# A change to a kernel

A Trainium2 kernel in raw Bass. Each change is traced through the code before it is run; then its result is given, and at the end why.

## The inputs

The reference program's inputs, by name, type and shape:

~~~text
x: float32 [8, 128, 128]
ctx_1024: float32 [8, 120, 128]
L0_attn_Wqkv: float32 [384, 128]
L0_attn_Wg: float32 [16, 128]
L0_attn_bg: float32 [16]
L0_attn_Wb: float32 [16, 128]
L0_attn_bb: float32 [16]
L0_attn_Wout: float32 [128, 128]
L0_xattn_Wq: float32 [128, 128]
L0_xattn_bq: float32 [128]
L0_xattn_Wk: float32 [128, 128]
L0_xattn_bk: float32 [128]
L0_xattn_Wv: float32 [128, 128]
L0_xattn_bv: float32 [128]
L0_xattn_Wo: float32 [128, 128]
L0_xattn_bo: float32 [128]
L0_ffn_W1: float32 [128, 512]
L0_ffn_b1: float32 [512]
L0_ffn_quantum_phases: float32 [512]
L0_ffn_quantum_weights_real: float32 [512]
L0_ffn_quantum_weights_imag: float32 [512]
L0_ffn_W2: float32 [512, 128]
L0_ffn_b2: float32 [128]
L1_attn_W_in: float32 [128, 512]
L1_attn_b_in: float32 [512]
L1_attn_W_x: float32 [256, 32]
L1_attn_b_x: float32 [32]
L1_attn_W_dt: float32 [256, 256]
L1_attn_b_dt: float32 [256]
L1_attn_W_out: float32 [256, 128]
L1_attn_b_out: float32 [128]
L1_attn_A_log: float32 [256, 16]
L1_attn_D_param: float32 [256]
L1_xattn_gamma_media: float32 [128]
L1_xattn_beta_media: float32 [128]
L1_xattn_gamma_lat: float32 [128]
L1_xattn_beta_lat: float32 [128]
L1_xattn_Wq: float32 [128, 1024]
L1_xattn_bq: float32 [1024]
L1_xattn_Wkv: float32 [128, 2048]
L1_xattn_bkv: float32 [2048]
L1_xattn_Wo: float32 [1024, 128]
L1_xattn_bo: float32 [128]
L1_ffn_W_r: float32 [128, 128]
L1_ffn_W_k: float32 [128, 128]
L1_ffn_W_v: float32 [128, 128]
L1_ffn_mu_r: float32 [128]
L1_ffn_mu_k: float32 [128]
~~~

## The kernel

This version passes the check below. Parts that the changes do not touch are left out, as marked.

~~~python
from contextlib import ExitStack
import numpy as np
import concourse.bass as bass
from concourse import mybir
F32 = mybir.dt.float32
BF16 = mybir.dt.bfloat16
ALU = mybir.AluOpType
ACT = mybir.ActivationFunctionType
AX = mybir.AxisListType
P = 128
B, T, D = 8, 128, 128
BT = B * T
HB = B // 2
BANK = 512
H, DH = 16, 8
# ... lines 16 to 18 left out
TC = 120
NM = TC // 16
NK = NM * 16
FF = 512
NF = FF // P
DI = 256
NH = DI // P
# ... lines 26 to 28 left out
EPS = 1e-5
TWO_PI = float(2 * np.pi)
PI_F = float(np.nextafter(np.float32(np.pi), np.float32(0)))
# ... lines 32 to 43 left out
ROWS = ["bo0", "b2", "b_out", "bo1", "g_lat", "be_lat"]
# ... lines 45 to 59 left out
def columns(pack):
    at, out = 0, {}
# ... lines 62 to 65 left out
def decoder(nc, first, x, early, context, fold, late, rows, out):
    with ExitStack() as ctx:
        sems = {}
        def S(name):
            name = RIDES[name][0] if name in RIDES else name
            if name not in sems:
                sems[name] = ctx.enter_context(nc.semaphore(name))
            return sems[name]
# ... lines 74 to 83 left out
        def W(name):
            pack, at, w = where[name]
            return tiles[pack][:, at:at + w]
        row_in = sb("rows_in", [P, len(ROWS), D])
        pick = sb("pick_wide", [3 * 2 * NS, NS, P], BF16)
        ident = W("ident")
# ... lines 90 to 102 left out
        mv = sb("mv", [P, B, 2])
        veps = sb("veps", [P, B])
        rstd = sb("rstd", [P, B])
# ... lines 106 to 109 left out
        mhalf = sb("mhalf", [P, B])
# ... lines 111 to 113 left out
        cmean_rstd = sb("cmean_rstd", [P, B])
        table = sb("table", [P, 1])
        neg_a = sb("neg_a", [P, NH, NS])
        arena = sb("arena", [P, 27000])
# ... lines 118 to 131 stand in the diff
            def __call__(self, n):
                self.at += n
                assert self.at <= arena.shape[1], self.at
                return arena[:, self.at - n:self.at]
        def bank(k, n=1):
            return ps[:, k * BANK:(k + n) * BANK]
# ... lines 138 to 141 left out
        A = Arena()
        qkvt = A(B * (3 * D + 2 * H)).rearrange("p (n b h) -> p n b h", b=B, h=H)
        sq = A(2 * DH * P).rearrange("p (n b h) -> p n b h", b=B, h=H)
        end = A.at
        A.at = 0
        sub_t = A(NC * 2 * DH * C)
        solved = A.at
        A.at = 0
        u_terms = A(2 * C * DH * (DH + 1)).rearrange("p (n i t j) -> p n i t j", n=2, t=C, i=DH)
        s_terms = A(2 * DH * DH * (C + 1)).rearrange("p (n i j t) -> p n i j t", n=2, i=DH, j=DH)
        A.at = max(A.at, solved)
# ... lines 153 to 156 left out
        A.at = end
        norm2 = [bank(5)[:, 0:T], bank(4)[:, 2 * T:3 * T]]
        inv = A(2 * T)
        K = A(T * DH).rearrange("p (t j) -> p t j", j=DH)
        Q = A(T * DH).rearrange("p (t j) -> p t j", j=DH)
# ... lines 162 to 173 left out
        NR = NC // 2
# ... lines 175 to 178 left out
        osb, ot = K.rearrange("p t j -> p (t j)"), Q.rearrange("p t j -> p (t j)")
        otT = arena[:, turned_at:turned_at + BT]
# ... lines 181 to 190 left out
        A = Arena()
        s2_q = A(BT)
        s2_max, s2_den, s2_rden = A(B * H), A(B * H), A(B * H)
        s2_e, s2_p = A(B * NK), A(B * NK)
        s2_pT, s2_oT = A(BT), A(BT)
        s3_banks = (0, 4, 6, 2)
        s3_th, s3_n, s3_sin, s3_cf, s3_bias = (sb(f"s3_{name}", [P, n * NF])[:] for name, n in
                                               (("th", 2), ("n", 2), ("sin", 2), ("cf", 1), ("bias", 1)))
        A = Arena()
# ... lines 200 to 202 left out
        dtu = A(NH * BT).rearrange("p (n t) -> p n t", n=NH)
# ... lines 204 to 218 left out
        s3_ang = arena[:, hist_at:hist_at + NF * BT].rearrange("p (n t) -> p n t", n=NF)
# ... lines 220 to 286 left out
        def _(sp):
# ... lines 288 to 294 left out
            sp.dma_start(row_in[:], rows.partition_broadcast(P)).then_inc(S("rows_in"), 16)
# ... lines 296 to 309 left out
        def _(ve):
# ... lines 311 to 315 left out
                ve.wait_ge(S("vector_step"), count[0])
            def then(ins):
                step(ins)
                join()
# ... lines 320 to 325 stand in the diff
                ts(veps[:, g * HB:(g + 1) * HB], mv[:, g * HB:(g + 1) * HB, 1], EPS, None, ALU.add).then_inc(S("var"), 1)
            def latent_variance(g):
                h = slice(g * HB, (g + 1) * HB)
                ts(lat_rstd[:, h], mv[:, h, 1], 1 + EPS, EPS * EPS, ALU.mult, ALU.add)
            def landing(g, k):
                rows = bank(k).rearrange("p (b c) -> p b c", b=HB)
                return {g * HB + i: rows[:, i] for i in range(HB)}
            def add_residual(n, g, acc):
                h = slice(g * HB, (g + 1) * HB)
                ve.wait_ge(S("residual"), 2 * (n - 2) + g + 1)
                ve.wait_ge(S("projected"), (n - 1) * B + (g + 1) * HB)
                then(tt(xrow[:, n % 2, h], acc.rearrange("p (b c) -> p b c", b=HB), xres[:, h], ALU.add))
            def sbuf_rows(n):
                return {b: xrow[:, n % 2, b] for b in range(B)}
            def statistics(batches, src):
                for b in batches:
                    step(nc.vector.bn_stats(stats[:, b], src[b]))
                join()
                for b in batches:
# ... lines 345 to 352 stand in the diff
            for b in range(1, B, 2):
                ve.wait_ge(S("qkv_mm"), b + 1)
                nc.vector.tensor_copy(qkvt[:, :, b], bank(b)[:, 0:3 * D + 2 * H].rearrange("p (n h) -> p n h", h=H)).then_inc(S("qkv_odd"), 1)
                if b == B - 3:
# ... lines 357 to 363 left out
            def floored(n):
                ve.wait_ge(S("square_sum"), n + 1)
                ts(norm2[n], norm2[n], 1e-24, None, ALU.max).then_inc(S("floored"), 1)
# ... lines 367 to 371 left out
            ts(cveps[0:TC], cmv[0:TC, :, 1], EPS, None, ALU.add).then_inc(S("ctx_var"), 1)
# ... lines 373 to 395 left out
            at, rows_k = 0, []
# ... lines 397 to 427 left out
            for c in range(NC):
# ... lines 429 to 433 left out
                if c:
# ... lines 435 to 440 left out
                    for g, h in enumerate(rows_i):
                        half_join(g)
                        nc.vector.tensor_reduce(U[:, c, h], ut[:, h], AX.X, ALU.add).then_inc(S("u_ready"), 1)
                if c + 1 < NC:
# ... lines 445 to 450 left out
                    for g, h in enumerate(rows_i):
                        half_join(g)
                        nc.vector.tensor_reduce(state[:, c + 1, h], st[:, h], AX.X, ALU.add).then_inc(S("state_ready"), 1)
# ... lines 454 to 461 left out
            step(nc.vector.tensor_reduce(parts[:, 0], prod_s[:, :, ring].rearrange("p j c t i -> p (c t) i j"), AX.X, ALU.add))
            join()
            then(nc.vector.tensor_reduce(parts[:, 1], prod_a[:, 0:C, ring].rearrange("p j c t i -> p (c t) i j"), AX.X, ALU.add))
            tt(osb.rearrange("p (i t) -> p t i", i=DH)[:, first * C:], parts[:, 0], parts[:, 1], ALU.add).then_inc(S("osb_last"), 1)
            def key_rows(n):
                ve.wait_ge(S("key0_mm"), n + 1)
                stt(key0[:, n * HB:(n + 1) * HB],
                    bank(n)[:, 0:HB * TC].rearrange("p (b t) -> p b t", b=HB)[:, :, 0:NK], W("bk0"),
                    W("mask_k").unsqueeze(1).to_broadcast([P, HB, NK]), ALU.add, ALU.mult).then_inc(S("key0"), 1)
            def value_rows(n):
                ve.wait_ge(S("val0_mm"), n + 1)
                tt(val0[0:NK, n * HB:(n + 1) * HB], bank(6 + n)[0:NK].rearrange("p (b c) -> p b c", b=HB),
                   W("mask_v")[0:NK].unsqueeze(1).to_broadcast([NK, HB, D]), ALU.mult).then_inc(S("val0"), 1)
            def half(g):
# ... lines 476 to 488 stand in the diff
            value_rows(0)
            value_rows(1)
            def by_head(ap, g):
                return ap[:, g * HB:(g + 1) * HB].unsqueeze(2).to_broadcast([P, HB, NM, H])
            s2m, s2d, s2r = (ap.rearrange("p (b h) -> p b h", h=H) for ap in (s2_max, s2_den, s2_rden))
            s2e, s2p = (ap.rearrange("p (b m h) -> p b m h", b=B, h=H) for ap in (s2_e, s2_p))
            def shifted(g):
                h = slice(g * HB, (g + 1) * HB)
# ... lines 497 to 507 stand in the diff
            normal(1, 1, 3)
            shifted(0)
            probabilities(0)
            shifted(1)
            probabilities(1)
            landed(2, 0, 2)
            normal(2, 0, 2)
            landed(2, 1, 3)
            normal(2, 1, 3)
            def fraction(k):
                ve.wait_ge(S("angle"), 2 * (k + 1))
                if k >= 2:
                    ve.wait_ge(S("fraction"), k - 1)
                whole, turns = s3_t[:, k % 2], s3_ang[:, k]
                then(ts(whole, turns, ROUND, None, ALU.add))
                stt(turns, whole, ROUND, turns, ALU.subtract, ALU.subtract).then_inc(S("fraction"), 1)
            def gate3(k):
                ve.wait_ge(S("sine"), k + 1)
                for m in range(2):
                    f = 2 * (k % 2) + m
                    ang = s3_ang[:, k, m * 512:(m + 1) * 512]
                    stt(ang, ang, s3_cf[:, f:f + 1], bank(s3_banks[k] + m), ALU.mult, ALU.add).then_inc(S("gated"), 1)
            def rectified(k):
                for m in range(2):
                    f = 2 * (k % 2) + m
                    ts(s3_act[1][:, f], s3_ang[:, k, m * 512:(m + 1) * 512], W("b1")[:, f:f + 1], 0.0,
                       ALU.add, ALU.max).then_inc(S("act3_second"), 1)
            def last_fraction(m):
                ve.wait_ge(S("angle"), 7 + m)
                ve.wait_ge(S("fraction"), 2 + m)
                at = slice(m * 512, (m + 1) * 512)
                whole, turns = s3_t[:, 1, at], s3_ang[:, 3, at]
                then(ts(whole, turns, ROUND, None, ALU.add))
                stt(turns, whole, ROUND, turns, ALU.subtract, ALU.subtract).then_inc(S("fraction"), 1)
            fraction(0)
            fraction(1)
            gate3(0)
            gate3(1)
# ... lines 546 to 553 stand in the diff
            rectified(2)
            rectified(3)
            def b_left(g):
                ve.wait_ge(S("xdbl"), g + 1)
                ve.wait_ge(S("bc_high"), g + 1)
                return tt(bc_r[32:64, cols(g)], bc_f[0:32, cols(g)], bc_parts[0:32, cols(g)], ALU.subtract)
            def b_low(g):
                tt(bc_parts[64:96, cols(g)], bc_r[32:64, cols(g)], bc_parts[32:64, cols(g)],
                   ALU.subtract).then_inc(S("bc_parts"), 1)
            h0 = cols(0)
# ... lines 564 to 576 stand in the diff
            then(tt(dtu[:, 0, h0], dt[:, 0, h0], u4[:, 0, h0], ALU.mult))
            def drive_of(q):
                g, n, s = at_step(q)
                ve.wait_ge(S("b_mm"), q + 1)
                if s == 0 and q:
                    ve.wait_ge(S("dtu_ready"), q // NS)
                tt(chain(q), dtu[:, n, cols(g)], chain(q), ALU.mult).then_inc(S("drive"), 1)
            def scan_of(q):
# ... lines 585 to 588 left out
                nc.vector.tensor_tensor_scan(hist[:, q % NBUF], fade[:, q % NFADE], chain(q), 0.0,
                                             ALU.mult, ALU.add).then_inc(S("scan"), 1)
            def gate_turned(m):
                ve.wait_ge(*after("y_back", m + 1))
                ve.wait_ge(S("gz"), m + 1)
                at = cols(m // 2)
                tt(yg[:, m % 2, at], y_back(m), gz[:, m % 2, at], ALU.mult).then_inc(S("y_gated"), 1)
            def variances(g):
# ... lines 597 to 599 left out
                ts(veps[:, h], mv[:, h, 1], EPS, None, ALU.add).then_inc(S("var"), 1)
            def normal4(g):
                norm_finish(4, g, range(g * HB, (g + 1) * HB), sbuf_rows(0), xrow[:, 0])
            def latents(g):
                ve.wait_ge(S("lat_rstd"), g + 1)
                for b in range(g * HB, (g + 1) * HB):
                    ts(kv_lat[:, b], xrow[:, 0, b], mv[:, b, 0:1], lat_rstd[:, b:b + 1], ALU.subtract, ALU.mult).then_inc(S("normed"), 1)
# ... lines 607 to 647 left out
            def add5(b):
# ... lines 649 to 651 left out
                tt(xrow[:, 1, b], out5_bank(b), xres[:, b], ALU.add).then_inc(S("y5_out"), 1)
            def stat5(b):
# ... lines 654 to 656 left out
                for first, last in PARTS:
                    if b == last - 1:
                        ts(veps[:, first:last], mv[:, first:last, 1], EPS, None, ALU.add).then_inc(S("var"), 1)
# ... lines 660 to 669 left out
            def variances6(part):
                first, last = PARTS[part]
                statistics(range(first, last), sbuf_rows(0))
                ts(veps[:, first:last], mv[:, first:last, 1], EPS, None, ALU.add).then_inc(S("var"), 1)
# ... lines 674 to 712 left out
        def _(po):
# ... lines 714 to 719 left out
            def then(ins):
                step(ins)
                join()
            tt, ts = nc.gpsimd.tensor_tensor, nc.gpsimd.tensor_scalar
            nc.gpsimd.memset(low, 0.0).then_inc(S("cleared"), 1)
            nc.gpsimd.memset(att, 0.0).then_inc(S("cleared"), 1)
            nc.gpsimd.memset(mhalf[:], -0.5).then_inc(S("cleared"), 1)
# ... lines 727 to 743 left out
            ts(bgcum, bgcum, -1.0, None, ALU.mult).then_inc(S("decayed"), 1)
# ... lines 745 to 752 left out
            at = 0
# ... lines 754 to 777 left out
            for c in range(NC):
# ... lines 779 to 784 left out
                if c < NC - 1:
                    if c:
                        po.wait_ge(S("u_ready"), 2 * c)
                    else:
# ... lines 789 to 794 stand in the diff
            def residual(n, g, bias):
                h = slice(g * HB, (g + 1) * HB)
                po.wait_ge(S("normed"), normed(n - 1))
                tt(xres[:, h], xrow[:, (n - 1) % 2, h], bias.unsqueeze(1).to_broadcast([P, HB, D]),
                   ALU.add).then_inc(S("residual"), 1)
            def residual_half(n, g, bias):
                h = slice(g * HB, (g + 1) * HB)
                po.wait_ge(S("normed"), normed(n - 1, HB * (g + 1)))
                tt(xres[:, h], xrow[:, (n - 1) % 2, h], bias.unsqueeze(1).to_broadcast([P, HB, D]),
                   ALU.add).then_inc(S("residual"), 1)
            po.wait_ge(S("late_in"), 16)
            step(ts(s3_th[:, 0:NF], W("theta"), 1.0, None, ALU.mult))
            step(ts(s3_th[:, NF:], W("theta"), TWO_PI / 4, None, ALU.add))
            join()
            then(ts(s3_n, s3_th, 1 / TWO_PI, ROUND, ALU.mult, ALU.add))
            then(ts(s3_n, s3_n, ROUND, None, ALU.subtract))
            then(ts(s3_sin, s3_n, 6.28125, None, ALU.mult))
            then(tt(s3_th, s3_th, s3_sin, ALU.subtract))
            then(ts(s3_sin, s3_n, TWO_PI - 6.28125, None, ALU.mult))
            then(tt(s3_th, s3_th, s3_sin, ALU.subtract))
            ts(s3_th, s3_th, PI_F, -PI_F, ALU.min, ALU.max).then_inc(S("theta"), 1)
            po.wait_ge(S("theta"), 1)
            then(ts(s3_bias, W("b1"), 0.1, None, ALU.mult))
            then(tt(s3_bias, s3_bias, s3_th[:, 0:NF], ALU.add))
            ts(s3_bias, s3_bias, 1 / TWO_PI, None, ALU.mult).then_inc(S("theta"), 1)
            po.wait_ge(S("rows_in"), 16)
            power(1, 0)
# ... lines 822 to 827 stand in the diff
            join()
# ... lines 829 to 840 stand in the diff
            residual_half(4, 0, row_in[:, ROWS.index("b_out")])
            def kept_of(m):
                return dtu[:, m % 2, cols(m // 2)]
            def exp_of(m):
# ... lines 845 to 847 left out
            def softplus(m, part):
                if part == 0:
                    po.wait_ge(S("dt_exp"), m + 1)
                    step(ts(kept_of(m), exp_of(m), 1.0, 1.0, ALU.mult, ALU.add))
                if part == 1:
                    join()
                    step(ts(kept_of(m), kept_of(m), 1.0, -1.0, ALU.mult, ALU.add))
                if part == 2:
                    join()
                    step(tt(kept_of(m), exp_of(m), kept_of(m), ALU.subtract))
                if part == 3:
                    join()
                    po.wait_ge(S("dt_relu"), m + 1)
                    step(tt(dt_of(m), dt_of(m), kept_of(m), ALU.add))
                if part == 4:
                    join()
                    po.wait_ge(S("dt_log"), m + 1)
                    tt(dt_of(m), dt_of(m), dt_l[:, m - 1], ALU.add).then_inc(S("dt"), 1)
# ... lines 866 to 869 left out
            def latent_scale(g):
                h = slice(g * HB, (g + 1) * HB)
                po.wait_ge(S("var"), halves(4, g))
                return tt(lat_rstd[:, h], lat_rstd[:, h], mhalf[:, h], ALU.pow)
            def scaled_latents(g, part):
# ... lines 875 to 878 left out
                else:
                    join()
                    tt(kv_lat[:, h], kv_lat[:, h], row_in[:, ROWS.index("be_lat")].unsqueeze(1).to_broadcast([P, HB, D]),
                       ALU.add).then_inc(S("kv_lat"), 1)
            for q in range(NQ - 1):
# ... lines 884 to 891 left out
                if q == 0:
# ... lines 893 to 895 left out
                    po.wait_ge(S("rstd"), halves(3, 1))
                    tt(mean_rstd[:, h], mean_rstd[:, h], rstd[:, h], ALU.mult).then_inc(S("mean_rstd3"), 1)
                if q == NK4 + 9:
                    po.wait_ge(S("fold_bo_sum"), 1)
                    tt(fold_bo[:], fold_bo[:], row_in[:, ROWS.index("bo1")], ALU.add).then_inc(S("fold_bo"), 1)
                if q == NK4 + 5:
# ... lines 902 to 905 left out
                    po.wait_ge(S("rstd"), halves(4, 0))
                    tt(mean_rstd[:, 0:HB], mean_rstd[:, 0:HB], rstd[:, 0:HB], ALU.mult).then_inc(S("mean_rstd"), 1)
# ... lines 908 to 921 left out
            ts(omm[:, 0:1], W("mu_k"), -1.0, 1.0, ALU.mult, ALU.add).then_inc(S("one_minus_mu"), 1)
            ts(omm[:, 1:2], W("mu_r"), -1.0, 1.0, ALU.mult, ALU.add).then_inc(S("one_minus_mu"), 1)
            po.wait_ge(S("one_minus_mu"), 2)
            for n, (w, mu) in enumerate((("w_k", "mu_k"), ("w_r", "mu_r"))):
                ts(w_now[:, n], W(w), W(mu), None, ALU.mult).then_inc(S("w_mixed"), 1)
                ts(w_prev[:, n], W(w), omm[:, n:n + 1], None, ALU.mult).then_inc(S("w_mixed"), 1)
            po.wait_ge(S("seen_used"), NQ)
            nc.gpsimd.memset(xpad[:, :, 0:1], 0.0).then_inc(S("xpad"), 1)
            for n, part in ORDER[ORDER.index((5, 0)):]:
                first, last = PARTS[part]
                po.wait_ge(S("var"), halves(n, part))
                tt(rstd[:, first:last], veps[:, first:last], mhalf[:, first:last], ALU.pow).then_inc(S("rstd"), 1)
        @block.scalar
        def _(ac):
            act = nc.scalar.activation
            tables = [0]
            def table_of(function):
                if tables[0]:
                    ac.wait_ge(S("table"), tables[0])
                act(table[:], ident[:, 0:1], function, bias=float(function == ACT.Ln)).then_inc(S("table"), 1)
                tables[0] += 1
            def columns_out(n, g):
                ac.wait_ge(S("turned"), (n - 1) * B + HB * (g + 1))
                act(xcol[:, g * HB:(g + 1) * HB], turned_bank(n, g).rearrange("p (b t) -> p b t", b=HB),
                    ACT.Copy).then_inc(S("xcol"), 1)
            def squared(b):
                act(sq[:, :, b], qkvt[:, 0:2 * DH, b], ACT.Square).then_inc(S("square"), 1)
            for b in range(0, B, 2):
                ac.wait_ge(S("qkv_mm"), b + 1)
                act(qkvt[:, :, b], bank(b)[:, 0:3 * D + 2 * H].rearrange("p (n h) -> p n h", h=H), ACT.Copy).then_inc(S("qkv_even"), 1)
# ... lines 952 to 971 left out
            act(k_ps, K, ACT.Copy).then_inc(S("k_ps"), 1)
            ac.wait_ge(S("w_start"), 1)
            ac.wait_ge(S("beta_v"), 1)
            act(w_ps[:, own], X[:, own, :, DH:], ACT.Copy).then_inc(S("w_ps"), 1)
            ac.wait_ge(S("late_in"), 16)
            act(pick[:], W("pick")[0:96, 0:NS].unsqueeze(2).to_broadcast([96, NS, P]), ACT.Copy).then_inc(S("pick"), 1)
            for g in range(2):
                ac.wait_ge(S("fold_qk_mm"), 4 * (g + 1))
                act(fold_qk[:, 4 * g:4 * g + 4], bank(6 + g).rearrange("p (h c) -> p h c", h=4), ACT.Copy).then_inc(S("fold_qk"), 1)
            ac.wait_ge(S("ctx_rstd"), 1)
            for b in range(B):
                act(kv_ctx[0:TC, b], kv_ctx[0:TC, b], ACT.Identity, bias=cmean_rstd[0:TC, b:b + 1],
                    scale=crstd[0:TC, b:b + 1]).then_inc(S("ctx_norm"), 1)
            ac.wait_ge(S("low_ready"), 1)
            ac.wait_ge(S("k_end"), 1)
            act(kend_ps, Kend.rearrange("p c t j -> p c j t"), ACT.Copy).then_inc(S("kend_ps"), 1)
            def raw_scores(t):
                k, n = (6, NC * t * (t + 1) // 2) if t < C - 1 else (7, 0)
                ac.wait_ge(S("att_mm"), 1 if t < C - 1 else 2)
                act(att[:, :, t, 0:t + 1], bank(k)[:, n:n + NC * (t + 1)].rearrange("p (c i) -> p c i", i=t + 1),
                    ACT.Copy).then_inc(S("att_raw"), 1)
            ac.wait_ge(S("cleared"), 4)
            ac.wait_ge(S("solved"), 1)
            act(U[:, 0], v_ps[:, 0].rearrange("p t i -> p i t"), ACT.Copy).then_inc(S("u_first"), 1)
            act(X[:, 1:NC - NP, :, 0:DH], v_ps[:, 1:NC - NP], ACT.Copy).then_inc(S("u_first"), 1)
            def outputs_out(g):
                n = (NR - g * NTAIL) * C
                ac.wait_ge(S("o_mm"), NR * (g + 1) - g * NTAIL)
                act(osb.rearrange("p (i t) -> p i t", i=DH)[:, :, g * NR * C:g * NR * C + n],
                    bank(6 + g)[:, 0:n * DH].rearrange("p (t i) -> p i t", i=DH), ACT.Copy).then_inc(S("osb"), 1)
            for c in range(NC - 1):
# ... lines 1003 to 1006 left out
                if c == NC - NP - 1:
                    ac.wait_ge(S("solved_last"), 1)
                    act(w_lent, X[:, lent, :, DH:], ACT.Copy).then_inc(S("w_ps"), 1)
                if c:
                    if c >= 3:
                        ac.wait_ge(S("u_ready"), 2 * (c - 2))
                    act(u_terms[:, c % 2, :, :, DH], X[:, c, :, 0:DH].rearrange("p t i -> p i t"), ACT.Copy).then_inc(S("u0_laid"), 1)
# ... lines 1014 to 1016 left out
                act(s_terms[:, c % 2, :, :, C], state[:, c], ACT.Copy, scale=gcum[:, c, C - 1:C]).then_inc(S("s_laid"), 1)
                if c < C:
                    raw_scores(c)
            ac.wait_ge(S("u_ready"), 2 * (NC - 3))
# ... lines 1021 to 1038 stand in the diff
            def mixed0(g):
                ac.wait_ge(S("o0_mm"), HB * (g + 1))
                act(s2_oT[:, g * 512:(g + 1) * 512], bank(g), ACT.Identity, bias=W("bv0")).then_inc(S("o0"), 1)
            columns_out(1, 0)
# ... lines 1043 to 1049 left out
            act(na, W("a_log"), ACT.Exp).then_inc(S("neg_a"), 1)
            ac.wait_ge(S("neg_a"), 1)
            act(na, na, ACT.Copy, scale=-1.0).then_inc(S("neg_a"), 1)
# ... lines 1053 to 1055 left out
            act(s3_sin, s3_th, ACT.Sin).then_inc(S("theta_sin"), 1)
            turned0(1)
            mixed0(1)
            def angle(k, blocks=(0, 1)):
                for m in blocks:
                    f = 2 * (k % 2) + m
                    ac.wait_ge(S("hid_mm"), 2 * k + m + 1)
                    act(s3_ang[:, k, m * 512:(m + 1) * 512], bank(s3_banks[k] + m), ACT.Identity,
                        bias=s3_bias[:, f:f + 1], scale=0.1 / TWO_PI).then_inc(S("angle"), 1)
            def rectified(k):
                for m in range(2):
                    f = 2 * (k % 2) + m
                    ac.wait_ge(S("gated"), 2 * k + m + 1)
                    act(s3_act[0][:, f], s3_ang[:, k, m * 512:(m + 1) * 512], ACT.Relu,
                        bias=W("b1")[:, f:f + 1]).then_inc(S("act3"), 1)
            def sine(k):
                ac.wait_ge(S("fraction"), k + 1)
                act(s3_ang[:, k], s3_ang[:, k], ACT.Sin, scale=-2 * PI_F).then_inc(S("sine"), 1)
# ... lines 1074 to 1077 left out
            sine(0)
            angle(2, (0,))
            sine(1)
            angle(2, (1,))
            rectified(0)
# ... lines 1083 to 1096 stand in the diff
            def gate_in(n, g, k):
                ac.wait_ge(S("z_mm"), NH * g + n + 1)
                act(gz[:, n, cols(g)], bank(k), ACT.Silu, bias=W("b_in")[:, NH + n:NH + n + 1]).then_inc(S("gz"), 1)
            def rows_b(g, k):
# ... lines 1101 to 1106 left out
            def step_relu(m, k, dst):
                ac.wait_ge(S("dt_mm"), m + 1)
                act(dst, bank(k), ACT.Relu, bias=W("b_dt")[:, m % 2:m % 2 + 1]).then_inc(S("dt_relu"), 1)
            def step_exp(m, dst):
                ac.wait_ge(S("dt_abs"), m + 1)
                act(dst, dst, ACT.Exp, scale=-1.0).then_inc(S("dt_exp"), 1)
# ... lines 1113 to 1117 left out
            def fading(q):
# ... lines 1119 to 1123 left out
                act(fade[:, q % NFADE].rearrange("p (b t) -> p b t", t=T)[:, :, 1:],
                    dt[:, n, cols(g)].rearrange("p (b t) -> p b t", t=T)[:, :, 1:], ACT.Exp,
                    scale=neg_a[:, n, s:s + 1]).then_inc(S("fade"), 1)
# ... lines 1127 to 1134 left out
            ac.wait_ge(S("dt_lost"), 1)
# ... lines 1136 to 1142 left out
            def latents_out(g):
                ac.wait_ge(S("turned"), 3 * B + HB * (g + 1))
                act(kvT[:, g * HB:(g + 1) * HB, TC:], bank(6 + g).rearrange("p (b t) -> p b t", b=HB), ACT.Identity,
                    bias=W("be_lat"), scale=W("g_lat")).then_inc(S("kvT_lat"), 1)
            def query_out(g, h):
                ac.wait_ge(S("q5_mm"), g * XH + h + 1)
                act(s5_q[g][h], query_bank(g, h), ACT.Identity,
                    bias=fold_bq[:, h:h + 1], scale=float(D) ** -0.5).then_inc(S("q5"), 1)
# ... lines 1151 to 1157 left out
            def turned_out(u):
# ... lines 1159 to 1161 left out
                act(s5_pT[:, u % 2], turned5_bank(u), ACT.Copy).then_inc(S("probT5"), 1)
            def mixed_out(u):
# ... lines 1164 to 1166 left out
                act(s5_z[:, u % 4], mixed5_bank(u), ACT.Copy).then_inc(S("z5"), 1)
            def y_out(m):
                ac.wait_ge(S("seen_used"), (m + 1) * NS)
                act(yg[:, m % 2, cols(m // 2)], y_bank(m), ACT.Copy).then_inc(S("y0_out"), 1)
# ... lines 1171 to 1178 left out
            for q in range(NQ):
# ... lines 1180 to 1184 left out
                if q == 3:
                    for k in range(2):
                        ac.wait_ge(S("fold_vo_mm"), 4 * (k + 1))
                        act(fold_vo[:, 4 * k:4 * k + 4], bank(4 + k).rearrange("p (h c) -> p h c", h=4), ACT.Copy).then_inc(S("fold_vo"), 1)
                if q == 2:
                    ac.wait_ge(*after("mean_rstd3", 1))
                    for b in range(HB):
                        act(xrow[:, 1, HB + b], bank(7)[:, b * D:(b + 1) * D], ACT.Identity, bias=mean_rstd[:, HB + b:HB + b + 1],
                            scale=rstd[:, HB + b:HB + b + 1]).then_inc(S("normed"), 1)
# ... lines 1194 to 1207 left out
                if q == 19:
                    ac.wait_ge(S("bc_left"), 2)
                    act(bc_parts[32:64, cols(1)], bc_r[32:64, cols(1)], ACT.Copy).then_inc(S("bc_mid"), 1)
# ... lines 1211 to 1225 left out
                if q in (29, 30):
                    k = q - 29
                    ac.wait_ge(S("ctxT5_mm"), HB * (k + 1))
                    act(kvT[:, k * HB:(k + 1) * HB, 0:TC], bank(CTX_BANKS[k]).rearrange("p (b t) -> p b t", b=HB)[:, :, 0:TC],
                        ACT.Identity, bias=W("be_med"), scale=W("g_med")).then_inc(S("kvT_ctx"), 1)
# ... lines 1231 to 1239 left out
                if q == NK4 + 6:
                    ac.wait_ge(S("lat_rstd"), 1)
                    for b in range(HB):
                        act(kv_lat[:, b], bank(4)[:, b * D:(b + 1) * D], ACT.Identity, bias=lat_mean[:, b:b + 1],
                            scale=lat_rstd[:, b:b + 1]).then_inc(S("normed"), 1)
                if q == NK4 + 8:
                    latents_out(0)
                    ac.wait_ge(*after("mean_rstd", 1))
                    for b in range(HB):
                        act(xrow[:, 0, b], bank(4)[:, b * D:(b + 1) * D], ACT.Identity, bias=mean_rstd[:, b:b + 1],
                            scale=rstd[:, b:b + 1]).then_inc(S("normed"), 1)
# ... lines 1251 to 1266 left out
            def columns6_out(part):
                first, last = PARTS[part]
                ac.wait_ge(S("turned"), 4 * B + last)
                act(xpad[:, first:last, 1:], bank(turned6[part])[:, 0:(last - first) * T].rearrange("p (b t) -> p b t", t=T),
                    ACT.Copy).then_inc(S("xpad"), 1)
# ... lines 1272 to 1278 left out
            def tanh6(part):
                first, last = PARTS[part]
                ac.wait_ge(S("r6_mm"), last)
                act(gate6[:, first * T:last * T], bank(turned6[part])[:, 0:(last - first) * T], ACT.Tanh,
                    scale=0.5).then_inc(S("recept"), 1)
# ... lines 1284 to 1309 left out
        def _(pe):
            mm, turn = nc.tensor.matmul, nc.tensor.transpose
# ... lines 1312 to 1315 left out
            def turn_half(n, g):
                for b in range(g * HB, (g + 1) * HB):
                    pe.wait_ge(S("normed"), normed(n, b + 1))
                    turn(turned_bank(n, g)[:, b % HB * T:(b % HB + 1) * T], xrow[:, n % 2, b], ident).then_inc(S("turned"), 1)
            pe.wait_ge(S("first_in"), 16)
            for b in range(B):
                if b == HB:
                    pe.wait_ge(S("second_in"), 16)
                mm(bank(b)[:, 0:3 * D + 2 * H], xT[:, b], W("w_qkvgb"), start=True, stop=True).then_inc(S("qkv_mm"), 1)
# ... lines 1325 to 1366 left out
            for c in range(0, NC - NTAIL, 4):
# ... lines 1368 to 1374 left out
                at = c % NR * C * DH
                for n, (pr, terms) in enumerate(((prod_s, DH), (prod_a, C))):
                    pe.wait_ge(S("prods"), 2 * (c + n_c - 1) + n + 1)
                    for j in range(terms):
                        ins = mm(bank(6 + c // NR)[:, at:at + n_c * C * DH], ident,
# ... lines 1380 to 1387 left out
                mm(bank(g)[:, 0:HB * TC], W("wk0"), W("ctxT")[:, g * HB * TC:(g + 1) * HB * TC],
                   start=True, stop=True).then_inc(S("key0_mm"), 1)
            key0_of(0)
            key0_of(1)
# ... lines 1392 to 1412 stand in the diff
                    ins = mm(bank(6, 2)[0:NK, b * D:(b + 1) * D], cT[:, b, 0:NK], W("wv0"), start=True, stop=True)
                ins.then_inc(S("val0_mm"), 1)
            def query0(g):
                pe.wait_ge(S("xcol"), g + 1)
                mm(bank(g), W("wq0"), xcol[:, g * HB:(g + 1) * HB], start=True, stop=True).then_inc(S("q0_mm"), 1)
            def scores0(g):
                pe.wait_ge(S("q0"), g + 1)
                for b in range(g * HB, (g + 1) * HB):
                    mm(bank(2, 2)[:, b * T:b * T + NK], s2_q[:, b * T:(b + 1) * T], key0[:, b],
                       start=True, stop=True).then_inc(S("score0"), 1)
            def turn_probabilities0(g):
                pe.wait_ge(S("prob0"), g + 1)
                for b in range(g * HB, (g + 1) * HB):
                    turn(bank(4, 2)[0:NK, b * T:(b + 1) * T], s2_p[:, b * NK:(b + 1) * NK], ident).then_inc(S("probT0_mm"), 1)
            def mix0(g):
                pe.wait_ge(S("probT0"), g + 1)
                pe.wait_ge(S("val0"), g + 1)
                for b in range(g * HB, (g + 1) * HB):
                    mm(bank(0, 2)[:, b * T:(b + 1) * T], val0[0:NK, b], s2_pT[0:NK, b * T:(b + 1) * T],
# ... lines 1432 to 1443 left out
            scores0(0)
            turn_half(1, 1)
            stay_awake(2, 1)
            query0(1)
# ... lines 1448 to 1454 stand in the diff
            project2(0)
            turn_probabilities0(1)
            residual_in(2, 1, 3)
            mix0(1)
# ... lines 1459 to 1491 left out
            for b in range(HB):
                pe.wait_ge(S("normed"), normed(3, b + 1))
                turn(bank(4 - b // 2 * 3)[:, b % 2 * T:(b % 2 + 1) * T], xrow[:, 1, b], ident).then_inc(S("turned"), 1)
# ... lines 1495 to 1541 left out
            def turn_back(m):
                pe.wait_ge(S("y0_out"), m + 1)
                for b in range(HB):
                    at = (m // 2 * HB + b) * T
# ... lines 1546 to 1557 left out
            def turn_latents(g):
                for b in range(g * HB, (g + 1) * HB):
                    pe.wait_ge(S("normed"), normed(7, b + 1))
                    turn(bank(6, 2)[:, b * T:(b + 1) * T], kv_lat[:, b], ident).then_inc(S("turned"), 1)
# ... lines 1562 to 1848 left out
~~~

## The check

Each version is built for the chip and then run in the instruction-level simulator with its race detector on. The run must end, and the outputs must be finite and agree with the reference within bounds. A version can fail by a data race, a semaphore race, a deadlock, NaN or inf, wrong values, a read of memory that it has not written, or a refusal by the build. The simulator fills memory that was never written with NaN and refuses most reads of bytes that still belong to an earlier tile. The race detector takes semaphore waits and drains, with what follows from them, as order. Queue order serves between TensorE's matmuls and transposes, except in the row-tile case below; on another engine it does not order a compute instruction's write after an earlier compute instruction's read, whatever the distance. It also counts as data races, when nothing orders them, two engines on one PSUM bank and 32-partition quadrant, reads included; two matmuls from different row tiles of one tiling mode into one bank and quadrant; and two Pool instructions in which different Q7 cores both read or both write the same 16 partitions, the cores being counted from each operand's start partition. A wait on an engine's compute instruction covers its earlier compute instructions. Most reads of SBUF or PSUM bytes last written under another tensor's name are refused, padding included.

## Change 1, to the kernel above

~~~diff
--- before.py
+++ after.py
@@ -118,14 +118,24 @@
         ps = ctx.enter_context(nc.psum_tensor("ps", [P, 8 * BANK], F32))
         PARTS = [(0, HB), (HB, B - 1), (B - 1, B)]
         ORDER = [(1, 0), (1, 1), (2, 0), (2, 1), (3, 0), (3, 1), (4, 0), (4, 1), (5, 0), (6, 0), (5, 1), (5, 2), (6, 1), (6, 2)]
+        PAIRED = [(1, 0), (2, 0), (2, 1), (3, 0)]
         def normed(n, k=B):
             if n in (4, 7):
                 return 3 * B + k + (HB if n == 4 else 0) + (HB if k > HB else 0)
             if n == 5 and k > HB or n == 6 and k <= HB:
                 return 5 * B + HB + k
             return {1: 0, 2: B, 3: 2 * B, 5: 5 * B, 6: 6 * B}[n] + k
+        def o_rows_bank(i):
+            return (bank(6)[:, i * P:(i + 1) * P] if i < 4 else bank(7 if i < 6 else 5)[:, i % 2 * P:(i % 2 + 1) * P])
+        def o_cols_bank(pair):
+            return bank(4 + pair)[:, 0:2 * T]
         def halves(n, g):
-            return ORDER.index((n, g)) + 1
+            at = ORDER.index((n, g)) + 1
+            return at + sum(part in PAIRED for part in ORDER[:at])
+        def pair_of(g, i):
+            return range(g * HB + 2 * i, g * HB + 2 * i + 2)
+        def pair_count(n, g, i):
+            return halves(n, g) - 1 + i
         class Arena:
             def __init__(self):
                 self.at = 0
@@ -320,6 +330,13 @@
             tt, stt, ts = nc.vector.tensor_tensor, nc.vector.scalar_tensor_tensor, nc.vector.tensor_scalar
             def landed(n, g, k):
                 ve.wait_ge(S("projected"), (n - 1) * B + (g + 1) * HB)
+                if (n, g) in PAIRED:
+                    for i in range(2):
+                        two = pair_of(g, i)
+                        statistics(two, landing(g, k))
+                        h = slice(two[0], two[-1] + 1)
+                        ts(veps[:, h], mv[:, h, 1], EPS, None, ALU.add).then_inc(S("var"), 1)
+                    return
                 statistics(half(g), landing(g, k))
                 if n == 4:
                     latent_variance(g)
@@ -345,8 +362,11 @@
                     step(nc.vector.bn_aggr(mv[:, b], stats[:, b]))
                 join()
             def norm_finish(n, part, batches, src, dst):
-                ve.wait_ge(S("rstd"), halves(n, part))
                 for b in batches:
+                    if (n, part) in PAIRED and b % 2 == 0:
+                        ve.wait_ge(S("rstd"), pair_count(n, part, b % HB // 2))
+                    elif b == batches[0]:
+                        ve.wait_ge(S("rstd"), halves(n, part))
                     ts(dst[:, b], src[b], mv[:, b, 0:1], rstd[:, b:b + 1],
                        ALU.subtract, ALU.mult).then_inc(S("normed"), 1)
                 ve.wait_ge(S("normed"), normed(n, batches[-1] + 1))
@@ -476,13 +496,14 @@
                 return range(g * HB, (g + 1) * HB)
             def normal(n, g, k):
                 norm_finish(n, g, half(g), landing(g, k), xrow[:, n % 2])
-            ve.wait_ge(S("o_rows_mm"), DH)
-            nc.vector.tensor_copy(ot[:, 0:512].rearrange("p (n i) -> p n i", i=DH),
-                                  bank(6, 2).rearrange("p (i n) -> p n i", i=DH)[:, 0:P // 2]).then_inc(S("o_rows"), 1)
-            ve.wait_ge(S("o_cols_mm"), HB)
-            nc.vector.tensor_copy(otT[:, 0:512], bank(4)).then_inc(S("o_cols"), 1)
+            ve.wait_ge(S("o_rows_mm"), 4)
+            nc.vector.tensor_copy(ot.rearrange("p (n i) -> p n i", i=DH)[:, :, 0:4],
+                                  bank(6).rearrange("p (i n) -> p n i", n=P)).then_inc(S("o_rows"), 1)
+            for g in range(2):
+                ve.wait_ge(S("o_cols_mm"), 4 * g + 2)
+                nc.vector.tensor_copy(otT[:, 512 * g:512 * g + 256], o_cols_bank(2 * g)).then_inc(S("o_cols"), 1)
+            key_rows(0)
             landed(1, 0, 2)
-            key_rows(0)
             normal(1, 0, 2)
             key_rows(1)
             landed(1, 1, 3)
@@ -497,11 +518,13 @@
                 ve.wait_ge(S("score0"), (g + 1) * HB)
                 sc = bank(2 + g).rearrange("p (b n) -> p b n", b=HB)[:, :, 0:NK]
                 then(nc.vector.tensor_reduce(s2m[:, h], sc.rearrange("p b (m h) -> p b h m", h=H), AX.X, ALU.max))
-                tt(s2e[:, h], sc.rearrange("p b (m h) -> p b m h", h=H), by_head(s2m, g),
-                   ALU.subtract).then_inc(S("score0_shift"), 1)
+                for i in range(2):
+                    two = slice(2 * i, 2 * i + 2)
+                    tt(s2e[:, h][:, two], sc.rearrange("p b (m h) -> p b m h", h=H)[:, two], by_head(s2m, g)[:, two],
+                       ALU.subtract).then_inc(S("score0_shift"), 1)
             def probabilities(g):
                 h = slice(g * HB, (g + 1) * HB)
-                ve.wait_ge(S("exp0"), g + 1)
+                ve.wait_ge(S("exp0"), 2 * (g + 1))
                 then(nc.vector.tensor_reduce(s2d[:, h], s2e[:, h].rearrange("p b m h -> p b h m"), AX.X, ALU.add))
                 then(nc.vector.reciprocal(s2r[:, h], s2d[:, h]))
                 tt(s2p[:, h], s2e[:, h], by_head(s2r, g), ALU.mult).then_inc(S("prob0"), 1)
@@ -546,8 +569,8 @@
             fraction(2)
             last_fraction(0)
             landed(3, 0, 0)
+            normal(3, 0, 0)
             last_fraction(1)
-            normal(3, 0, 0)
             gate3(2)
             gate3(3)
             ve.wait_ge(S("gated"), 2 * NF)
@@ -564,13 +587,13 @@
             ve.wait_ge(S("dt_exp"), 1)
             then(ts(dtu[:, 0, h0], bank(4), 1.0, None, ALU.add))
             stt(dtu[:, 0, h0], dtu[:, 0, h0], 1.0, bank(4), ALU.subtract, ALU.subtract).then_inc(S("dt_lost"), 1)
+            ve.wait_ge(S("dt_lost"), 1)
+            ve.wait_ge(S("dt_relu"), 1)
+            then(tt(dt[:, 0, h0], bank(0), dtu[:, 0, h0], ALU.subtract))
             b_left(0).then_inc(S("bc_left"), 1)
             ve.wait_ge(S("bc_left"), 1)
             then(nc.vector.tensor_copy(bc_parts[32:64, h0], bc_r[32:64, h0]))
             b_low(0)
-            ve.wait_ge(S("dt_lost"), 1)
-            ve.wait_ge(S("dt_relu"), 1)
-            then(tt(dt[:, 0, h0], bank(0), dtu[:, 0, h0], ALU.subtract))
             ve.wait_ge(S("dt_log"), 1)
             tt(dt[:, 0, h0], bank(5), dt[:, 0, h0], ALU.add).then_inc(S("dt"), 1)
             ve.wait_ge(S("dt"), 1)
@@ -789,6 +812,12 @@
                         po.wait_ge(*after("u_first", 1))
                     within_chunk(tt, c).then_inc(S("prods"), 1)
             def power(n, g):
+                if (n, g) in PAIRED:
+                    for i in range(2):
+                        h = slice(pair_of(g, i)[0], pair_of(g, i)[-1] + 1)
+                        po.wait_ge(S("var"), pair_count(n, g, i))
+                        tt(rstd[:, h], veps[:, h], mhalf[:, h], ALU.pow).then_inc(S("rstd"), 1)
+                    return
                 h = slice(g * HB, (g + 1) * HB)
                 po.wait_ge(S("var"), halves(n, g))
                 tt(rstd[:, h], veps[:, h], mhalf[:, h], ALU.pow).then_inc(S("rstd"), 1)
@@ -822,6 +851,9 @@
             power(1, 1)
             residual_half(2, 0, row_in[:, ROWS.index("bo0")])
             residual_half(2, 1, row_in[:, ROWS.index("bo0")])
+            power(2, 0)
+            residual_half(3, 0, row_in[:, ROWS.index("b2")])
+            power(2, 1)
             po.wait_ge(S("theta_sin"), 1)
             step(tt(s3_n[:, 0:NF], s3_sin[:, NF:], W("w_re"), ALU.mult))
             step(tt(s3_n[:, NF:], s3_sin[:, 0:NF], W("w_im"), ALU.mult))
@@ -829,12 +861,9 @@
             then(tt(s3_cf, s3_n[:, 0:NF], s3_n[:, NF:], ALU.add))
             then(tt(s3_cf, s3_cf, W("w_im"), ALU.mult))
             ts(s3_cf, s3_cf, 0.1, None, ALU.mult).then_inc(S("gate_factor"), 1)
-            power(2, 0)
-            residual_half(3, 0, row_in[:, ROWS.index("b2")])
-            power(2, 1)
+            power(3, 0)
             po.wait_ge(S("projected"), 2 * B + HB)
             residual_half(3, 1, row_in[:, ROWS.index("b2")])
-            power(3, 0)
             nc.gpsimd.memset(fade.rearrange("p n (b t) -> p (n b) t", t=T)[:, :, 0:1], 0.0).then_inc(S("fade_zero"), 1)
             for n in range(NH):
                 ts(diag_d[:, n], ident, W("d_skip")[:, n:n + 1], None, ALU.mult).then_inc(S("diag_d"), 1)
@@ -1021,18 +1050,21 @@
             act(u_terms[:, (NC - 1) % 2, :, :, DH], X[:, NC - 1, :, 0:DH].rearrange("p t i -> p i t"), ACT.Copy).then_inc(S("u0_laid"), 1)
             table_of(ACT.Exp)
             outputs_out(1)
-            ac.wait_ge(S("o_rows"), 1)
-            act(ot[:, 512:].rearrange("p (n i) -> p n i", i=DH),
-                bank(6, 2).rearrange("p (i n) -> p n i", i=DH)[:, P // 2:], ACT.Copy).then_inc(S("o_rows_second"), 1)
-            ac.wait_ge(S("o_cols_mm"), 2 * HB)
-            act(otT[:, 512:], bank(5), ACT.Copy).then_inc(S("o_cols_second"), 1)
+            for i, k in ((4, 7), (6, 5)):
+                ac.wait_ge(S("o_rows_mm"), i + 2)
+                act(ot.rearrange("p (n i) -> p n i", i=DH)[:, :, i:i + 2],
+                    bank(k)[:, 0:2 * P].rearrange("p (i n) -> p n i", i=2), ACT.Copy).then_inc(S("o_rows_second"), 1)
+            for g in range(2):
+                ac.wait_ge(S("o_cols_mm"), 4 * g + 4)
+                act(otT[:, 512 * g + 256:512 * (g + 1)], o_cols_bank(2 * g + 1), ACT.Copy).then_inc(S("o_cols_second"), 1)
             def queries0(g):
                 ac.wait_ge(S("q0_mm"), g + 1)
                 act(s2_q[:, g * 512:(g + 1) * 512], bank(g), ACT.Identity, bias=W("bq0")).then_inc(S("q0"), 1)
             def exponentials0(g):
-                e = s2_e[:, g * HB * NK:(g + 1) * HB * NK]
-                ac.wait_ge(S("score0_shift"), g + 1)
-                act(e, e, ACT.Exp, scale=float(DH) ** -0.5).then_inc(S("exp0"), 1)
+                for i in range(2 * g, 2 * g + 2):
+                    e = s2_e[:, i * 2 * NK:(i + 1) * 2 * NK]
+                    ac.wait_ge(S("score0_shift"), i + 1)
+                    act(e, e, ACT.Exp, scale=float(DH) ** -0.5).then_inc(S("exp0"), 1)
             def turned0(g):
                 ac.wait_ge(S("probT0_mm"), HB * (g + 1))
                 act(s2_pT[0:NK, g * 512:(g + 1) * 512], bank(4 + g)[0:NK], ACT.Copy).then_inc(S("probT0"), 1)
@@ -1083,14 +1115,16 @@
             rectified(1)
             angle(3)
             sine(2)
-            for m in range(2):
+            def last_sine(m):
+                at = slice(m * 512, (m + 1) * 512)
                 ac.wait_ge(S("fraction"), 4 + m)
-                ins = act(s3_ang[:, 3, m * 512:(m + 1) * 512], s3_ang[:, 3, m * 512:(m + 1) * 512], ACT.Sin, scale=-2 * PI_F)
-            ins.then_inc(S("sine"), 1)
+                return act(s3_ang[:, 3, at], s3_ang[:, 3, at], ACT.Sin, scale=-2 * PI_F)
+            last_sine(0)
             for m in range(2):
                 ac.wait_ge(S("turned"), 2 * B + 2 * (m + 1))
                 act(xcol[:, 2 * m:2 * m + 2], bank(4 - 3 * m)[:, 0:2 * T].rearrange("p (b t) -> p b t", b=2),
                     ACT.Copy).then_inc(S("xcol"), 1)
+            last_sine(1).then_inc(S("sine"), 1)
             def inner(n, g, k):
                 ac.wait_ge(S("u_mm"), NH * g + n + 1)
                 act(u4[:, n, cols(g)], bank(k), ACT.Silu, bias=W("b_in")[:, n:n + 1]).then_inc(S("u_in"), 1)
@@ -1392,21 +1426,21 @@
             pe.wait_ge(S("osb"), 2)
             pe.wait_ge(S("osb_last"), 1)
             for i in range(DH):
-                turn(bank(6, 2)[:, i * P:(i + 1) * P], osb[:, i * T:(i + 1) * T], ident).then_inc(S("o_rows_mm"), 1)
+                turn(o_rows_bank(i), osb[:, i * T:(i + 1) * T], ident).then_inc(S("o_rows_mm"), 1)
             def turn_outputs(g):
                 for b in range(g * HB, (g + 1) * HB):
-                    turn(bank(4, 2)[:, b * T:(b + 1) * T], ot[:, b * D:(b + 1) * D], ident).then_inc(S("o_cols_mm"), 1)
+                    turn(o_cols_bank(b // 2)[:, b % 2 * T:(b % 2 + 1) * T], ot[:, b * D:(b + 1) * D], ident).then_inc(S("o_cols_mm"), 1)
             def project1(g):
                 for b in range(g * HB, (g + 1) * HB):
+                    if b % 2 == 0:
+                        pe.wait_ge(S("o_cols_second" if b % HB else "o_cols"), g + 1)
                     mm(bank(2, 2)[:, b * D:(b + 1) * D], otT[:, b * T:(b + 1) * T], W("w_out0"),
                        start=False, stop=b % HB == HB - 1).then_inc(S("projected"), 1)
             pe.wait_ge(S("o_rows"), 1)
+            pe.wait_ge(S("o_rows_second"), 2)
             turn_outputs(0)
-            pe.wait_ge(S("o_rows_second"), 1)
             turn_outputs(1)
-            pe.wait_ge(S("o_cols"), 1)
             project1(0)
-            pe.wait_ge(S("o_cols_second"), 1)
             project1(1)
             for g in range(2):
                 for b in range(g * HB, (g + 1) * HB):
@@ -1448,7 +1482,7 @@
             stay_awake(2, 0)
             scores0(1)
             turn_probabilities0(0)
-            pe.wait_ge(S("score0_shift"), 1)
+            pe.wait_ge(S("score0_shift"), 2)
             residual_in(2, 0, 2)
             mix0(0)
             stay_awake(1, 6)
~~~

### Trace

1. The diff, in order.
- Helpers: `PAIRED`, `o_rows_bank` (banks 6, 7, 5), `o_cols_bank` (banks 4 to 7), a new `halves`, `pair_of`, `pair_count`.
- Vector: `landed` and `norm_finish` work per pair on `veps`, `var`, `rstd`.
- Vector: `o_rows` and `o_cols` copies become one i-slice and two quarter copies; `key_rows(0)` moves up.
- Vector: `score0_shift` and `exp0` go from 2 to 4 counts.
- Vector: `normal(3, 0, 0)` moves ahead of `last_fraction(1)`; `b_left(0)`, its copy and `b_low(0)` move behind the `dt` subtraction.
- Pool: `power` per pair; `power(2, 0)`, `residual_half(3, 0, ...)`, `power(2, 1)` move ahead of the `theta_sin` wait; `power(3, 0)` moves ahead of the `projected` wait.
- Scalar: `o_rows_second`, `o_cols_second`, `exponentials0`, and `last_sine`.
- TensorE: new transposition banks, waits in `project1`, and `score0_shift` 2.

2. Counts. `halves` gives (1,0)=2, (1,1)=3, (2,0)=5, (2,1)=7, (3,0)=9, (3,1)=10. `pair_count` gives 1,2; 4,5; 6,7; 8,9. Vector increments `var` twice in each paired `landed`, once in (1,1), so 1,2,3,4,5,6,7,8,9 match; Pool's `rstd` runs the same. In `norm_finish`, b=0 waits for 4 and b=2 for 5 at (2,0); for b=4, `b % HB // 2` is 0, so 6, and b=6 gives 7. Matches.

3. Is `veps` or `mv` overwritten while read? The (2,0) statistics follow `normal(1, ...)`, which waited `rstd` (Pool has read `veps`) and ends with `ve.wait_ge(S("normed"), ...)`. Vector's own read of `mv` for `veps` precedes the `var` that Pool waited on. Closed.

4. `o_rows`. TensorE turns i=0..3 into bank 6 at 0..511, 4 and 5 into bank 7 at 0..255, 6 and 7 into bank 5 at 0..255, after `osb` 2 and `osb_last` 1. Those waits cover all earlier Scalar and Vector work, including anything that used bank 5. Vector reads bank 6 at count 4, Scalar bank 7 at 6 and bank 5 at 8, so no bank is written while it is read. Shapes: `ot` as [128, 128, 8] sliced 0:4 against bank 6 as [128, 128, 4]; slices of 2 fit 256 elements. Writes to `ot` interleave but are disjoint.

5. `o_cols`. TensorE waits `o_rows` 1 and `o_rows_second` 2 before reusing banks 5, 6, 7. Vector takes bank 4 at count 2 and bank 6 at 6; Scalar takes bank 5 at 4 and bank 7 at 8. `otT` quarters are 0:256, 256:512, 512:768, 768:1024. `project1` waits `o_cols` 1 before b=0, `o_cols_second` 1 before b=2, then 2 and 2 before b=4 and b=6. Do the later value matmuls in banks 6 and 7 collide with readers? `project1(1)` has already waited for both second copies; that closes it.

6. `key_rows(0)` needs `key0_mm` 1, issued on TensorE before the output turns. Its earlier read of bank 0 depends on nothing after it, so no cycle arises.

7. Scores. g=0 yields shifts 1 and 2, g=1 gives 3 and 4. Scalar waits `i + 1` for i=0..3 on slices of 2*NK, the same bytes as the batch pairs. `probabilities` waits 2 and 4. TensorE's `residual_in(2, 0, 2)` waits 2, after both reads of bank 2. Correct.

8. Sine and row turns. `sine(2)` needs fraction 3, `last_sine(0)` 4, `last_sine(1)` 5. The `xcol` copies between need `normed` from `normal(3, 0, 0)`, now ahead of `last_fraction(1)`, so Vector does not wait on the later Scalar work. Sine 4 comes with the second half and covers the first. Consistent.

9. Pool's moved block. Before: the gate factor instructions, ending in `ts(s3_cf, s3_cf, 0.1, None, ALU.mult).then_inc(S("gate_factor"), 1)`, stood ahead of `power(2, 0)`. After: `power(2, 0)`, `residual_half(3, 0)` and `power(2, 1)` come first, then the `theta_sin` wait and the `s3_cf` writes, then `power(3, 0)`. Is a cycle made? `power(2, 1)` needs `var` 7, which needs `residual_half(2, 1)`, already issued; `theta_sin` needs Pool's earlier `theta`. No cycle.

10. Who reads `s3_cf`? Vector's `gate3(k)`: `stt(ang, ang, s3_cf[:, f:f + 1], ...)`. Its only wait is `ve.wait_ge(S("sine"), k + 1)`. The printed Vector code from `landed(1, 0, 2)` to `gate3(3)` has no wait on `gate_factor`. A wait before that stretch would be circular: `theta_sin` follows the exponentials, which need Vector's shifts.

11. What ordered it before? `normal(2, 0, 2)` waited `rstd` for `power(2, 0)`, a Pool instruction after the `s3_cf` write, and a wait on a compute instruction covers its engine's earlier compute instructions. After, the `rstd` values Vector holds at `gate3(0)` are at most 7, from `power(2, 1)`, which now precedes the `s3_cf` writes. The next, 8 and 9 from `power(3, 0)`, is awaited only in `normal(3, 0, 0)`, after `gate3(0)` and `gate3(1)`.

12. Does another chain close it? `gate3(0)` waits `sine` 1; `sine(0)` waits `fraction` 1, Vector's own; `angle(0)` waits `hid_mm`, with `s3_bias` from `theta`, earlier on Pool. `residual` for (3,0) is now incremented before `s3_cf`; (3,1) comes after, but also after `projected` 20. Scalar lines 1074 to 1077 and some TensorE lines are left out, but the former must hold the second `columns_out` and the first angles, and neither needs `s3_cf`. The Trainium skill's overview says the engines run in parallel and synchronise only through semaphores, so nothing printed orders Pool's last writes against Vector's reads.

13. The `dt` move: `dt_relu` is awaited before `b_left`; whether Scalar needs `bc_left` before it stands in lines left out. `dt_lost` is incremented just before its wait, and `b_low(0)` still follows the copy through `then`.

14. Weighing: the bank reuse, pair counts and half-exponentials close. The unclosed place is `s3_cf`: its ordering rode on `power(2, 0)`, and the move removed it for `gate3(0)` and `gate3(1)`. A detector going by waits should report it whatever the timing. The forecast is a data race on `s3_cf`, Pool write against Vector read; a pass would need a `gate_factor` wait in an unseen TensorE or Scalar line.

Verdict before the run: it fails with a data race (chance of passing: 17 in 100).

### Result

The version failed with a data race.

~~~text
RaceCondition: Single-core race (core 0)
READ(s3_cf) without proper synchronization with prior op WRITE(s3_cf) which is Pool instruction #122, but this READ is only synchronized with Pool instructions through #117.
Prior Instruction I-2130 :  PL TensorScalarPtr wait:S[pool_step]>=24 out=[dt.float32@s3_cf_set:[[4, 128], [1, 4]]] in=[dt.float32@s3_cf_set:[[4, 128], [1, 4]], 0.1] op0=AluOpType.mult reverse0=False op1=AluOpType.bypass reverse1=False apply_transpose=False is_tensor_scalar_addr=False is_scalar_tensor_tensor=False is_tensor_tensor_scan=False negate_second_output=False  update:S[gate_factor]++1
Current Instruction I-1040 : DVE TensorScalarPtr wait:S[sine]>=1 out=[dt.float32@arena_set+14080:[[27000, 128], [1, 512]]] in=[dt.float32@arena_set+14080:[[27000, 128], [1, 512]], dt.float32@s3_cf_set:[[4, 128], [1, 1]], dt.float32@ps_set:[[4096, 128], [1, 512]]] op0=AluOpType.mult reverse0=False op1=AluOpType.add reverse1=False apply_transpose=False is_tensor_scalar_addr=False is_scalar_tensor_tensor=True is_tensor_tensor_scan=False negate_second_output=False  update:S[gated]++1
~~~

## Trying a fix

Steps 9 to 12 found it: `gate3(0)`, DVE I-1040, reads `s3_cf` on `S[sine]>=1`, synchronized only through Pool #117, while I-2130, Pool #122, writes it. The repair supplies `gate_factor` 1 before Vector's first read; one wait serves both early gates.

~~~diff
--- before.py
+++ after.py
@@ -565,4 +565,5 @@
             fraction(0)
             fraction(1)
+            ve.wait_ge(S("gate_factor"), 1)
             gate3(0)
             gate3(1)
~~~

The wait names the increment on the last `s3_cf` write, so all four `gate3` calls follow it. Pool gets there after `power(2, 1)`, whose `var` 7 Vector has already given, and after `theta_sin`, which Scalar issues before the angles; no cycle shows. The risks are a second increment under `gate_factor` in left-out lines and a later fault hidden by this race, above all around the moved `dt` and `b_left` lines. Passing is more likely than not. Chance of passing: 82 in 100.

The patched version passed the check.

The pass confirms that the wait cures the fault and makes no deadlock in the simulator; the patched version was not run on a chip. It keeps the whole reordering and gives up only the freedom of Vector to start `gate3(0)` before Pool has ended the factor block. By the printed code, a `gate_factor` wait on Scalar before `sine(0)` should also serve, since `gate3(0)` waits for `sine` 1; it was not run. The moved `dt` lines were tested only together with the rest.

## Why change 1 failed

The rule that decides the case is the check's: a wait on an engine's compute instruction covers its earlier compute instructions, never its later ones. Before the change the factor block stood ahead of `power(2, 0)`, so the `rstd` wait in `normal(2, 0, 2)` covered it.

A chip could be harmed too: the Trainium skill's overview says engines synchronise only through semaphores, and none orders this pair, so a stale factor could be read. How often that would happen was not run.

The trace in hindsight. The forecast was right. Step 11 decided it, by finding that the `rstd` 7 wait had lost its cover over the `s3_cf` writes.

The counts of step 2 and the `projected` 20 of step 12 hold on a recount.

Two remarks rested on left-out lines: step 10's "`theta_sin` follows the exponentials", whose calls are not printed, and step 12's account of lines 1074 to 1077.

The result settles step 14's doubt: no unseen line ordered `gate_factor` before `gate3(0)`. The patched version's pass also leaves step 13's `bc_left` doubt without a fault in the simulator.

To carry over. When instructions on one engine are reordered past one that another engine waits on, list every earlier read and write that this wait covered. Check that each conflicting access on another engine is still ordered after it, by semaphore waits or drains and what follows from them, such as a wait on that instruction or, for compute instructions, on a later compute instruction of its engine, directly or through a chain of waits.
